# A change to a kernel

A Trainium2 kernel in raw Bass. Each change is traced through the code before it is run; then its result is given, and at the end why.

## The inputs

From the reference program:

~~~python
kernel_name = 'mk_prb_d4_jaxref_r8_775e81'
~~~

The reference program's inputs, by name, type and shape:

~~~text
L0_attn_inputs: float32 [16, 256, 128]
L0_attn_W_in: float32 [128, 512]
L0_attn_K_conv: float32 [4, 1, 256]
L0_attn_b_conv: float32 [256]
L0_attn_W_x: float32 [128, 96]
L0_attn_W_dt: float32 [64, 256]
L0_attn_b_dt: float32 [256]
L0_attn_A_log: float32 [256, 16]
L0_attn_D: float32 [256]
L0_attn_W_out: float32 [256, 128]
L0_attn_b_out: float32 [128]
L0_ffn_norm_weight: float32 [128]
L0_ffn_router_weight: float32 [16, 128]
L0_ffn_router_bias: float32 [16]
L0_ffn_fc1_weight: float32 [12, 512, 128]
L0_ffn_fc1_bias: float32 [12, 512]
L0_ffn_fc2_weight: float32 [12, 128, 512]
L0_ffn_fc2_bias: float32 [12, 128]
L0_ffn_constant_vectors: float32 [2, 128]
L1_attn_Wq: float32 [128, 128]
L1_attn_bq: float32 [128]
L1_attn_Wk: float32 [128, 128]
L1_attn_bk: float32 [128]
L1_attn_Wv: float32 [128, 128]
L1_attn_bv: float32 [128]
L1_attn_Wo: float32 [128, 128]
L1_attn_bo: float32 [128]
L1_ffn_w1: float32 [8, 352, 128]
L1_ffn_w2: float32 [8, 128, 352]
L1_ffn_w3: float32 [8, 352, 128]
L1_ffn_new_w1: float32 [1, 352, 128]
L1_ffn_new_w2: float32 [1, 128, 352]
L1_ffn_new_w3: float32 [1, 352, 128]
L1_ffn_gate_weight: float32 [8, 128]
L1_ffn_new_gate_weight: float32 [1, 128]
L1_ffn_gate_bias: float32 [1]
L2_attn_w_qkv: float32 [128, 384]
L2_attn_b_qkv: float32 [384]
L2_attn_a_q: float32 [8, 16]
L2_attn_b_q: float32 [16, 8]
L2_attn_a_v: float32 [8, 16]
L2_attn_b_v: float32 [16, 8]
L2_attn_w_proj: float32 [128, 128]
L2_attn_b_proj: float32 [128]
L2_ffn_ln_g: float32 [128]
L2_ffn_ln_b: float32 [128]
L2_ffn_attn_w: float32 [128, 128]
L2_ffn_attn_b: float32 [128]
L2_ffn_gate_w: float32 [128, 8]
L2_ffn_w1: float32 [8, 128, 512]
L2_ffn_b1: float32 [8, 512]
L2_ffn_w2: float32 [8, 512, 128]
L2_ffn_b2: float32 [8, 128]
L2_ffn_next_w: float32 [128, 128]
L2_ffn_next_b: float32 [128]
L3_attn_ln_g: float32 [128]
L3_attn_ln_b: float32 [128]
L3_attn_W_in: float32 [128, 640]
L3_attn_b_in: float32 [640]
L3_attn_W_out: float32 [256, 128]
L3_attn_b_out: float32 [128]
L3_attn_gamma_q: float32 [128]
L3_attn_beta_q: float32 [128]
L3_attn_gamma_k: float32 [128]
L3_attn_beta_k: float32 [128]
L3_ffn_wg: float32 [128, 8]
L3_ffn_w1: float32 [8, 128, 512]
L3_ffn_b1: float32 [8, 512]
L3_ffn_w2: float32 [8, 512, 128]
L3_ffn_b2: float32 [8, 128]
~~~

## The kernel

This version passes the check below. Parts that the changes do not touch are left out, as marked.

~~~python
from collections import namedtuple
from contextlib import ExitStack, contextmanager
import concourse.bass as bass
from concourse import mybir
F32 = mybir.dt.float32
BF16 = mybir.dt.bfloat16
I32 = mybir.dt.int32
ALU = mybir.AluOpType
ACT = mybir.ActivationFunctionType
AX_X = mybir.AxisListType.X
P = 128
D = 128
BATCH, T = 16, 256
N = BATCH * T
NT = N // P
QT = T // P
# ... lines 17 to 20 left out
ROW, ID, WEIGHT, BLANKS = D + 2, D, D + 1, 4
TAKEN = -1e30
EXP_CENTRE = 2e-6
DI, DS, DTR, TAPS = 256, 16, 64, 4
DC = DI // P
E0, CAP0, F0, FIRST_MLP0 = 16, 512, 512, 4
# ... lines 27 to 32 left out
FC = F0 // P
# ... lines 34 to 36 left out
    def __init__(self, eng, sem, base=0):
        self.eng, self.sem, self.base, self.n = eng, sem, base, 0
# ... lines 39 to 43 left out
    def step(self, ins):
        self.add(ins)
        self.wait()
@contextmanager
def section(nc, title, *names):
    sems = [nc.alloc_semaphore(f"{title}_{n}") for n in names]
    with ExitStack() as ctx:
        def sb(name, shape, dt=F32):
            return ctx.enter_context(nc.sbuf_tensor(f"{title}_{name}", shape, dt))
# ... lines 53 to 55 left out
def rows(ap):
    return ap.rearrange("p a b -> p (a b)")
def setup(nc, g, t, x_in):
    with section(nc, "setup", "filled", "consts") as s, nc.Block() as block:
# ... lines 60 to 66 left out
        def _(pool):
            for b, v in ((g.ident, 0.0), (g.ident_b, 0.0), (g.ones_b, 1.0), (g.before, 0.0),
# ... lines 69 to 75 stand in the diff
                nc.gpsimd.affine_select(out=b[:], in_=b[:], compare_op=ALU.not_equal, fill=1.0, base=0,
                                        pattern=[[-1, P]], channel_multiplier=1).then_inc(s.consts, 1)
            nc.gpsimd.affine_select(out=g.before[:], in_=g.before[:], compare_op=ALU.is_ge, fill=1.0, base=0,
                                    pattern=[[-1, P]], channel_multiplier=1).then_inc(s.consts, 1)
            pool.wait_ge(s.consts, 4)
def mark_rows(nc, g, marked, k, w):
    nc.gpsimd.iota(g.xn_row[:, :, ID].bitcast(I32), pattern=[[P, NT]], base=k * N, channel_multiplier=1,
                   allow_small_or_imprecise_dtypes=True).then_inc(marked, 1)
    nc.gpsimd.tensor_copy(g.xn_row[:, :, WEIGHT], w).then_inc(marked, 1)
# ... lines 85 to 300 left out
def mamba_front(nc, g, t, u, gate_d, delta, bc_d, r, disp, ybuf, scattered, f):
    SHIFTS = ((1, 0), (0, -1), (2, 1), (3, 2))
    AT_COUNT, AT_SIGMOID = 3, 3
    CH = 512
# ... lines 305 to 316 stand in the diff
        b_dt = s.sb("b_dt", [P, DC])
        dtx = s.sb("dtx", [P, 2, CH])
        bc = s.sb("bc", [W, 2, CH])
        with ExitStack() as early:
            job = routing(nc, g, s, lambda name, shape, dt=F32: early.enter_context(
                nc.sbuf_tensor(f"route0_{name}", shape, dt)), t, "route0", E0, 2, CAP0, FIRST_MLP0, r, banks=(4, 5),
                scale=r.r2[:])
# ... lines 324 to 335 left out
        with nc.Block() as block:
            @block.sync
            def _(sp):
                for dst, src in ((w_dt_in, "m_w_dt_in"), (w_bc, "m_w_bc"), (w_dt, "m_w_dt"), (b_dt, "m_b_dt")):
                    sp.dma_start(dst[:], t[src]).then_inc(s.delta_in, 16)
# ... lines 341 to 351 stand in the diff
                for b in range(BATCH):
                    sp.wait_ge(s.gate_ready, b + 1)
# ... lines 354 to 356 left out
                for ch in range(BESIDE, NCH):
                    store_rows(ch)
# ... lines 359 to 375 stand in the diff
                    x = g.xn_t[:, cols(ch)]
                    if ch == 0:
                        pe.wait_ge(s.delta_in, 64)
                    elif ch == BESIDE + 1:
                        pe.wait_ge(s.act_done, BATCH)
                    else:
                        pe.wait_ge(s.dtx_done, before(ch) + 1)
                        pe.wait_ge(s.bc_done, before(ch) + 1)
                    nc.tensor.matmul(g.ps[:, dt_bank(ch), :], w_dt_in[:], x, start=True, stop=True)
                    nc.tensor.matmul(g.ps[0:W, bc_bank(ch), :], w_bc[:], x, start=True,
                                     stop=True).then_inc(s.dt_ready, 1)
# ... lines 387 to 396 left out
                for b in range(BATCH):
                    p, at = b % 2, b * T
# ... lines 399 to 424 left out
            def _(act):
# ... lines 426 to 428 left out
                def exponent(ch):
                    act.wait_ge(s.abs_done, ch + 1)
                    nc.scalar.activation(e[:, :, cols(ch)], e[:, :, cols(ch)], ACT.Exp,
                                         scale=-1.0).then_inc(s.exp_done, 1)
# ... lines 433 to 468 left out
            def _(dve):
                def take(ch):
# ... lines 471 to 474 left out
                    nc.vector.tensor_copy(dtx[:, ch % 2], g.ps[:, dt_bank(ch), :]).then_inc(s.dtx_done, 1)
                    nc.vector.tensor_copy(bc[:, ch % 2], g.ps[0:W, bc_bank(ch), :]).then_inc(s.bc_done, 1)
                def give(ch):
                    dve.wait_ge(s.z_ready, ch + 1)
# ... lines 479 to 481 left out
                    ins.then_inc(s.zb_done, 1)
                def finish(ch):
                    dve.wait_ge(s.ln_done, ch + 1)
# ... lines 485 to 497 stand in the diff
                take(BESIDE)
                take(BESIDE + 1)
# ... lines 500 to 509 left out
                finish(NCH - 1)
def mamba_scan(nc, g, t, u, gate_d, delta, bc_d, disp, ybuf, r, scattered, f):
    TT = 2 * T
    NB = N // TT
    NQ = NB * DS
    NU = NQ * DC
# ... lines 516 to 522 stand in the diff
    TURN, UP0, UP1, DOWN0, DOWN1 = 0, 2, 4, 6, 7
# ... lines 524 to 536 stand in the diff
        du = s.sb("du", [P, 2, DC, TT])
        b_rows = s.sb("b_rows", [P, HELD, TT])
        c_rows = s.sb("c_rows", [P, HELD, TT])
        hc = s.sb("hc", [P, RING, TT])
# ... lines 541 to 556 stand in the diff
        def first(ap):
            return ap.rearrange("p (k t) -> p k t", t=T)[:, :, 0]
        def inner(ap):
            return ap.rearrange("p (k t) -> p k t", t=T)[:, :, 1:T]
# ... lines 561 to 573 stand in the diff
                def load_gate(b):
                    if b >= 1:
                        sp.wait_ge(s.yg_ready, b * DC)
                    sp.dma_start(gate[:], gate_d[:, :, span(b)]).then_inc(s.gate_in, 16)
                def load_b(q):
                    if q >= NQ:
                        return
                    b, n = divmod(q, DS)
                    if q >= HELD:
                        sp.wait_ge(s.bu_made, (q - HELD + 1) * DC)
                    sp.dma_start(b_rows[:, q % HELD], bc_d[:, n, span(b)].to_broadcast([P, TT])).then_inc(b_in[q % HELD], 16)
                def load_c(q):
                    if q >= NQ:
                        return
                    b, n = divmod(q, DS)
                    if q >= HELD:
                        sp.wait_ge(s.hc_ready, (q - HELD + 1) * DC)
                    sp.dma_start(c_rows[:, q % HELD], bc_d[:, DS + n, span(b)].to_broadcast([P, TT])
                                 ).then_inc(c_in[q % HELD], 16)
                def load_weights(e):
                    if e >= 2:
# ... lines 595 to 608 stand in the diff
                load_gate(0)
                load_weights(0)
                load_weights(1)
                for q in range(NQ):
                    b, n = divmod(q, DS)
                    load_b(q + HELD)
# ... lines 615 to 630 stand in the diff
            def _(pool):
                nc.gpsimd.memset(exp_centre[:], EXP_CENTRE).then_inc(s.zeroed, 1)
# ... lines 633 to 649 stand in the diff
                    b, n = divmod(q, DS)
                    if n == 0:
                        pool.wait_ge(s.du_ready, (b + 1) * DC)
                    pool.wait_ge(b_in[q % HELD], (q // HELD + 1) * 16)
                    for c in range(DC):
                        i = q * DC + c
                        if i >= AHEAD:
                            pool.wait_ge(s.scan_done, i - AHEAD + 1)
                        nc.gpsimd.tensor_tensor(bu[:, i % AHEAD], b_rows[:, q % HELD], du[:, b % 2, c],
                                                ALU.mult).then_inc(s.bu_made, 1)
# ... lines 660 to 669 stand in the diff
                    if b >= 1:
# ... lines 671 to 674 left out
                def sum_states(i):
                    q, c = divmod(i, DC)
                    pe.wait_ge(s.hc_ready, i + 1)
                    nc.tensor.matmul(g.ps[:, Y_BANK[c], :], g.ident[:], hc[:, i % RING], start=False,
                                     stop=(q % DS == DS - 1)).then_inc(s.sum_done, 1)
                def project(b, k):
                    if k == 0:
# ... lines 682 to 694 stand in the diff
                        if e is None:
                            continue
                        pe.wait_ge(s.act_done, (e + 1) * FC)
                        i = 2 * half + part
                        out = g.ps[:, E1_BANK, i * D:(i + 1) * D]
                        for f in range(FC):
# ... lines 701 to 703 left out
                        if i == CT - 1:
                            ins.then_inc(s.y_ready, 1)
                    for half, offset in ((0, UP0), (1, UP1)):
# ... lines 707 to 709 left out
                        if half == 0 and part == 0:
                            pe.wait_ge(ew_in[e % 2], (e // 2 + 1) * 16)
                            pe.wait_ge(s.xt_ready, e + 1)
                        if half == 0 and part == 1 and e >= 1:
                            pe.wait_ge(s.y_out, e)
                        if half == 1:
                            pe.wait_ge(s.act_done, e * FC + part + 1)
                        f = 2 * half + part
                        nc.tensor.matmul(g.ps[:, (E0_BANK, E1_BANK)[part], :], ew[:, e % 2, f * P:(f + 1) * P], ext[:],
# ... lines 719 to 729 stand in the diff
                    b, n = divmod(q, DS)
# ... lines 731 to 737 left out
                    sum_states(2 * q)
# ... lines 739 to 744 stand in the diff
            @block.scalar
            def _(act):
                act.wait_ge(s.zeroed, 1)
                def decay(i):
                    q, c = divmod(i, DC)
                    b, n = divmod(q, DS)
                    if i >= RING:
                        act.wait_ge(s.hc_ready, i - RING + 1)
                    nc.scalar.copy(first(g.ps[:, DA + i % RING, :]), g.zeros[:, 0:2])
                    nc.scalar.activation(inner(g.ps[:, DA + i % RING, :]), inner(delta[:, c, span(b)]), ACT.Exp,
                                         scale=a_neg[:, c, n:n + 1], bias=exp_centre[:]).then_inc(s.da_ready, 1)
# ... lines 756 to 758 left out
                def expert(q):
                    e = phase(q, A_TURN)
                    if e is not None:
                        act.wait_ge(s.turned, e + 1)
                        if e >= 1:
                            act.wait_ge(s.h_ready, e * FC)
                        nc.scalar.copy(ext[:], g.ps[:, E0_BANK, :]).then_inc(s.xt_ready, 1)
                    for half, offset in ((0, A_UP0), (1, A_UP1)):
                        e = phase(q, offset)
                        if e is None:
                            continue
                        for f, at in ((2 * half, E0_BANK), (2 * half + 1, E1_BANK)):
                            act.wait_ge(s.h_ready, e * FC + f + 1)
                            if e >= 1 and f == 0:
                                act.wait_ge(s.y_ready, e)
# ... lines 774 to 789 stand in the diff
                for q in range(NQ):
                    b, n = divmod(q, DS)
                    decay(2 * q)
# ... lines 793 to 811 stand in the diff
                v = nc.vector
                def unit(i):
                    q, c = divmod(i, DC)
                    dve.wait_ge(s.da_ready, i + 1)
                    dve.wait_ge(s.bu_made, i + 1)
                    states = g.ps[:, DA + i % RING, :]
# ... lines 818 to 820 left out
                    if c == 0:
                        dve.wait_ge(c_in[q % HELD], (q // HELD + 1) * 16)
                    if i >= RING:
                        dve.wait_ge(s.sum_done, i - RING + 1)
                    v.tensor_tensor(hc[:, i % RING], states, c_rows[:, q % HELD], ALU.mult).then_inc(s.hc_ready, 1)
                def gated(b, c):
                    dve.wait_ge(s.sum_done, ((b + 1) * DS - 1) * DC + c + 1)
                    if c == 0:
                        dve.wait_ge(s.gate_in, (b + 1) * 16)
                        if b >= 1:
                            dve.wait_ge(s.o_ready, b * PIECES)
                    v.tensor_tensor(yg[:, c], g.ps[:, Y_BANK[c], :], gate[:, c], ALU.mult).then_inc(s.yg_ready, 1)
# ... lines 833 to 849 stand in the diff
                    if b >= 1 and n == 0:
                        gated(b - 1, 0)
# ... lines 852 to 870 stand in the diff
def scatter(nc, pool, done, src, disp, r, top, tiles=range(NT)):
    for i in tiles:
        for k in range(top):
            pool.indirect_dma_start(disp, bass.IndirectOffsetOnAxis(ap=r.scat_i[:, k, i:i + 1], axis=0),
# ... lines 875 to 880 stand in the diff
    biased = title in ("route0", "route1")
    bias = r.bias if title == "route0" else sb("bias", [P, E])
    rev = sb("rev", [P, E])
    lg = sb("lg", [P, NT, E])
    p = sb("p", [P, NT, E])
    tmp = sb("tmp", [P, NT, E])
# ... lines 887 to 890 left out
    rm = sb("rm", [P, K, NT])
# ... lines 892 to 896 left out
    slot = sb("slot", [P, K, NT])
    keep = sb("keep", [P, K, NT])
    scat = sb("scat", [P, K, NT])
# ... lines 900 to 907 left out
    token = sb("token", [P, NT])
    far = sb("far", [P, K, NT])
# ... lines 910 to 918 left out
        ch = chosen[:].rearrange("p t e -> p (t e)")
# ... lines 920 to 982 left out
    def vector_place(dve):
# ... lines 984 to 1013 left out
        else:
# ... lines 1015 to 1019 left out
            if first:
                kept = far
                c.step(v.scalar_tensor_tensor(out=far[:], in0=rm[:], scalar=float(E - first), in1=keep[:],
                                              op0=ALU.is_le, op1=ALU.mult))
            c.step(v.scalar_tensor_tensor(out=scat[:], in0=kept[:], scalar=-OUT_OF_RANGE, in1=slot[:],
# ... lines 1025 to 1042 stand in the diff
                c.step(v.tensor_scalar(val[:], val[:], 0.5, 0.5, ALU.mult, ALU.add))
            c.step(v.tensor_tensor(val[:], val[:], keep[:], ALU.mult))
            if K == 1:
                c.step(v.tensor_copy(r.w[:], val[:]))
            else:
                c.step(v.tensor_tensor(sm[:], val[:, 0, :], val[:, 1, :], ALU.add))
                c.step(v.scalar_tensor_tensor(out=sm[:], in0=sm[:], scalar=0.0, in1=sm[:],
# ... lines 1050 to 1055 stand in the diff
                       allow_small_or_imprecise_dtypes=True).then_inc(s.r_iota, 1)
        nc.gpsimd.iota(jot[:], pattern=[[1, TILES1]], base=0, channel_multiplier=0,
                       allow_small_or_imprecise_dtypes=True).then_inc(s.r_iota, 1)
        nc.gpsimd.iota(token[:], pattern=[[P, NT]], base=0, channel_multiplier=1,
                       allow_small_or_imprecise_dtypes=True).then_inc(s.r_iota, 1)
# ... lines 1061 to 1079 left out
def grouped(nc, g, s, sb, disp, ybuf, r, w13, w2):
# ... lines 1081 to 1088 left out
    x_in, stored = (s.x_in0, s.x_in1), (s.stored0, s.stored1)
    def load_tokens(sp, j):
        sp.dma_start(xin[:, j % 2, :], disp[j * P:(j + 1) * P, :]).then_inc(x_in[j % 2], 16)
# ... lines 1092 to 1105 left out
        def transpose(j):
            if j >= NJ:
                return
            pe.wait_ge(x_in[j % 2], (j // 2 + 1) * 16)
            if j >= 4:
                pe.wait_ge(s.y_out, j - 3)
            nc.tensor.transpose(g.ps[:, 4 * (j % 2), 0:P], xin[:, j % 2, :], g.ident[:]).then_inc(s.turned, 1)
# ... lines 1113 to 1218 left out
        r.rows_i = c.enter_context(nc.sbuf_tensor("rows1", [P, 2, NT], I32))
        r.scat_i = c.enter_context(nc.sbuf_tensor("places1", [P, 2, NT], I32))
        r.w = c.enter_context(nc.sbuf_tensor("w1", [P, 2, NT], F32))
        r.tile_e = c.enter_context(nc.sbuf_tensor("tile_e", [1, TILES1], I32))
        disp = nc.dram_tensor("disp1", (TILES1 * P, D), F32, kind="Internal").ap()
        ybuf = nc.dram_tensor("ybuf1", (TILES1 * P, D), F32, kind="Internal").ap()
# ... lines 1225 to 1227 left out
        r.scattered, r.weights_in = m.scattered, m.weights_in
# ... lines 1229 to 1248 left out
def layer3(nc, g, t, out):
    with ExitStack() as c:
        r = Names()
        r.rows_i = c.enter_context(nc.sbuf_tensor("rows3", [P, 1, NT], I32))
        r.scat_i = c.enter_context(nc.sbuf_tensor("places3", [P, 1, NT], I32))
        r.w = c.enter_context(nc.sbuf_tensor("w3", [P, 1, NT], F32))
        disp = nc.dram_tensor("disp3", (E3 * CAP3, ROW), F32, kind="Internal").ap()
        ybuf = nc.dram_tensor("ybuf3", (N, D), F32, kind="Internal").ap()
        r.r2 = c.enter_context(nc.sbuf_tensor("factor3", [P, NT], F32))
        r.row = None
        gated_and_experts(nc, g, t, out, disp, ybuf, r)
def gated_and_experts(nc, g, t, out, disp, ybuf, r):
    EC = EG // P
    STEPS = 4 * BATCH
    CUTS = ((0, 3), (3, 2))
    NC = E3 * len(CUTS)
    CT, WIDE = CAP3 // P, 3 * P
    W2, B1, B2, WN = FC * P, 2 * FC * P, 2 * FC * P + FC, 2 * FC * P + FC + D
    FIRST = 31
    HELD = 3
    GRP = 4
    NGRP = NT // GRP
# ... lines 1271 to 1288 left out
        ex_in, ew_in, stored = (s.ex_in0, s.ex_in1, s.ex_in2), (s.ew_in0, s.ew_in1), (s.stored0, s.stored1)
# ... lines 1290 to 1302 left out
        xs = s.sb("xs", [P, 4, QT, D])
# ... lines 1304 to 1311 left out
        at = s.sb("at", [P, QT, T])
        gt = s.sb("gt", [P, EC, T])
        exin = s.sb("exin", [P, HELD, CT, ROW])
        ext = s.sb("ext", [P, 2, WIDE])
        eht = s.sb("eht", [P, 2, FC, WIDE])
        eyo = s.sb("eyo", [P, 2, CUTS[0][1], D])
        gb = s.sb("gb", [P, NT, D])
        gathered = s.sems[len(ROUTE):len(ROUTE) + NGRP]
# ... lines 1320 to 1325 left out
        def combined_at(step):
            return [j for j in range(NGRP) if combine_step(j) == step]
# ... lines 1328 to 1330 left out
                def load_weights(e):
                    sp.wait_ge(s.y_out, 2 * e - 2)
                    sp.dma_start(ew[:, e % 2], t["f3_packed"][e]).then_inc(ew_in[e % 2], 16)
                def load_tokens(e):
                    if e >= HELD:
                        for p in range(2):
                            sp.wait_ge(stored[p], landed(p, e - HELD + 1))
                    sp.dma_start(exin[:, e % HELD], disp[e * CAP3:(e + 1) * CAP3, :].rearrange("(t p) d -> p t d", p=P)
                                 ).then_inc(ex_in[e % HELD], 16)
# ... lines 1340 to 1650 left out
                def combine(j):
                    dve.wait_ge(s.f_taken, (j + 1) * GRP // QT)
                    dve.wait_ge(gathered[j], 16)
                    for i in range(j * GRP, (j + 1) * GRP):
                        vv.scalar_tensor_tensor(out=g.x[:, i, :], in0=gb[:, i, :], scalar=r.w[:, 0, i:i + 1],
                                                in1=g.x[:, i, :], op0=ALU.mult, op1=ALU.add).then_inc(s.combined, 1)
# ... lines 1657 to 1682 left out
def projections(nc, g, s, sb, w, b, q_parts, k_parts, early_load):
    CH = 512
    NCH = N // CH
# ... lines 1686 to 1689 left out
    stored = (s.p_stored0, s.p_stored1, s.p_stored2, s.p_stored3)
    def sync(sp):
        for ch in range(NCH):
# ... lines 1693 to 1703 left out
        for ch in range(NCH - PB, NCH):
# ... lines 1705 to 1707 left out
        for ch in range(NCH):
# ... lines 1709 to 1737 left out
        for ch in range(NCH):
# ... lines 1739 to 1763 left out
        for ch in range(NCH):
# ... lines 1765 to 1772 left out
def attention(nc, g, title, prologue, project, wv, bv, wo, bo, q_parts, k_parts, causal, scale, moe=None, disp=None,
# ... lines 1774 to 1778 left out
    RING = 4
    BUFS = 4
    KR, KM = 48, 50
    HR = P // 2
    W = 3 * P if causal else 2 * T
    LOADS = 12 * 16
    OT0, OT1, BACK, TURN, VALUES, OUT = 2, 3, 4, 5, 6, 7
# ... lines 1786 to 1789 left out
    GRP = 4
    NGRP = NT // GRP
    NCH = N // 512
# ... lines 1793 to 1817 left out
        gathered = s.sems[:NGRP]
# ... lines 1819 to 1875 left out
            gb = s.sb("gb", [P, NT, D])
# ... lines 1877 to 2265 left out
    job.products, job.tensor, job.first, job.last = product, tensor, first, last
# ... lines 2267 to 2275 left out
def dense_experts(nc, g, s, sb, t):
    MB, RUN = 2, N // 2 // E2
    C = MB * RUN
    CT = C // P
# ... lines 2280 to 2293 left out
    xs = sb("xs", [P, E2, CT, D])
# ... lines 2295 to 2304 left out
    def load_weights(sp, e):
        sp.dma_start(w[:, e % 2], t["f2_packed"][e]).then_inc(w_in[e % 2], 16)
# ... lines 2307 to 2462 left out
    job.root, job.variance, job.factor = root, variance, factor
    return job
# ... lines 2465 to 2479 stand in the diff
        r.row = t["f0_norm"].to_broadcast([P, D])
        r.bias = l.enter_context(nc.sbuf_tensor("router_bias0", [P, E0], F32))
# ... lines 2482 to 2484 left out
        f.a_neg = l.enter_context(nc.sbuf_tensor("a_neg", [P, DC, DS], F32))
# ... lines 2486 to 2506 left out
def program(nc, t, out):
    with ExitStack() as ctx:
        def sb(name, shape, dt=F32):
            return ctx.enter_context(nc.sbuf_tensor(name, shape, dt))
        g = Names()
        g.ps = ctx.enter_context(nc.psum_tensor("banks", [P, 8, 512], F32))
        g.x = sb("x_tok", [P, NT, D])
        g.xn_row = sb("xn_tok", [P, NT, ROW])
        g.xn = g.xn_row[:, :, 0:D]
        g.xn_t = sb("xn_t", [P, N])
        g.ident = sb("ident", [P, P])
        g.ident_b = sb("ident_b", [P, P], BF16)
        g.ones_b = sb("ones_b", [P, P], BF16)
        g.before = sb("before", [P, P], BF16)
        g.ones_row = sb("ones_row", [1, P])
        g.zeros = sb("zeros", [P, 512])
# ... lines 2523 to 2533 left out
def layouts(i):
    import numpy as np
    def c(a):
        return np.ascontiguousarray(a)
# ... lines 2538 to 2552 left out
    def pack(w1, b1, w2, b2):
        w1, b1, w2, b2 = (np.asarray(a) for a in (w1, b1, w2, b2))
        e, _, f = w1.shape
        return c(np.concatenate([
            w1, w2.reshape(e, f // P, P, D).transpose(0, 2, 1, 3).reshape(e, P, -1),
            b1.reshape(e, f // P, P).transpose(0, 2, 1), np.broadcast_to(b2[:, None, :], (e, P, D))], axis=2))
    o["f0_norm_col"] = cols(i["L0_ffn_norm_weight"])
# ... lines 2560 to 2566 stand in the diff
                        for k in ("w1", "w2", "w3", "gate_weight"))
    o["f1_gate"] = c(gate.T)
    o["f1_gate_b"] = c(np.concatenate([np.zeros(E1 - 1, np.float32), np.asarray(i["L1_ffn_gate_bias"])])[None, :])
    o["f1_w13"] = c(np.concatenate([w1.transpose(2, 0, 1), w3.transpose(2, 0, 1)], axis=2))
# ... lines 2571 to 2623 left out
~~~

## The check

Each version is built for the chip and then run in the instruction-level simulator with its race detector on. The run must end, and the outputs must be finite and agree with the reference within bounds. A version can fail by a data race, a semaphore race, a deadlock, NaN or inf, wrong values, a read of memory that it has not written, or a refusal by the build. The simulator fills memory that was never written with NaN and refuses most reads of bytes that still belong to an earlier tile.

## Change 1, to the kernel above

~~~diff
--- before.py
+++ after.py
@@ -69,7 +69,8 @@
                          (g.ones_row, 1.0), (g.zeros, 0.0)):
                 nc.gpsimd.memset(b[:], v).then_inc(s.filled, 1)
             nc.gpsimd.memset(g.blank[:], 0.0).then_inc(s.filled, 1)
-            pool.wait_ge(s.filled, 7)
+            nc.gpsimd.memset(g.xn_row[:, :, D:ROW], 0.0).then_inc(s.filled, 1)
+            pool.wait_ge(s.filled, 8)
             nc.gpsimd.iota(g.blank[:, :, ID].bitcast(I32), pattern=[[0, BLANKS]], base=2 * N, channel_multiplier=0,
                            allow_small_or_imprecise_dtypes=True).then_inc(s.consts, 1)
             for b in (g.ident, g.ident_b):
@@ -305,12 +306,12 @@
     NCH = N // CH
     W = 2 * DS
     FROM, BESIDE = 6, 5
-    NEAR = (E0 - FIRST_MLP0) * CAP0
     with section(nc, "front", *ROUTE, "xz_ready", "gate_ready", "gate_out0", "gate_out1", "act_done", "biased",
-                 "b_out_in", "near_in", "delta_in", "dt_ready", "dtx_done", "z_ready", "zb_done", "bc_done",
+                 "marked", "const_added", "b_out_in", "rows_set", "delta_in", "dt_ready", "dtx_done", "z_ready", "zb_done", "bc_done",
                  "bc_out0", "bc_out1", "abs_done", "exp_done", "ln_done", "delta_done", "neg_a") as s:
         gate = s.sb("gate", [P, 2, DC, T])
         b_out = s.sb("b_out", [P, D])
+        consts = s.sb("consts", [P, 2, D])
         w_dt_in = s.sb("w_dt_in", [P, P])
         w_bc = s.sb("w_bc", [P, W])
         w_dt = s.sb("w_dt", [P, DI])
@@ -341,11 +342,10 @@
                 sp.dma_start(b_out[:], t["m_b_out"].to_broadcast([P, D])).then_inc(s.b_out_in, 16)
                 for dst, src in ((f.a_neg, "m_a_log"), (f.d_col, "m_d"), (f.w_out, "m_w_out")):
                     sp.dma_start(dst[:], t[src]).then_inc(f.scan_in, 16)
-                for i in range(2):
-                    sp.dma_start(ybuf[NEAR + i:NEAR + i + 1, :], t["f0_const"][1 - i:2 - i, :]).then_inc(s.near_in, 16)
-                sp.dma_start(ybuf[NEAR + 2:NEAR + 2 + N, :].rearrange("(t p) d -> p t d", p=P),
-                             g.xn[:]).then_inc(s.near_in, 16)
-                sp.dma_start(ybuf[NEAR + 2 + N:NEAR + 3 + N, :], g.zeros[0:1, 0:D]).then_inc(s.near_in, 16)
+                sp.dma_start(consts[:], t["f0_const"].to_broadcast([P, 2, D])).then_inc(s.b_out_in, 16)
+                for k in range(2):
+                    sp.dma_start(ybuf[k * N:(k + 1) * N, :].rearrange("(t p) d -> p t d", p=P),
+                                 g.xn[:]).then_inc(s.rows_set, 16)
                 def store_rows(ch):
                     sp.wait_ge(s.bc_done, ch + 1)
                     sp.dma_start(bc_d[0, :, cols(ch)], bc[:, ch % 2]).then_inc(bc_out[ch % 2], 16)
@@ -359,17 +359,21 @@
                 for p in range(2):
                     sp.wait_ge(gate_out[p], BATCH // 2 * 16)
                     sp.wait_ge(bc_out[p], NCH // 2 * 16)
-                sp.wait_ge(s.near_in, 64)
+                sp.wait_ge(s.rows_set, 32)
             @block.gpsimd
             def _(pool):
                 job.gpsimd(pool)
+                mark_choice(nc, g, s.marked, 0)
+                pool.wait_ge(s.marked, 1)
                 pool.wait_ge(s.r_placed, 1)
                 for i in range(SCATTERED_IN_FRONT):
-                    if i < SCATTERED_IN_FRONT - NCH + 1:
-                        pool.wait_ge(s.act_done, min(BATCH, 3 + 5 * i // 8))
-                    else:
-                        pool.wait_ge(s.ln_done, i - (SCATTERED_IN_FRONT - NCH))
-                    scatter(nc, pool, scattered, g.xn, disp, r, 2, range(i, i + 1))
+                    pool.wait_ge(s.act_done, min(BATCH, 3 + i // 2))
+                    for n in (2 * i, 2 * i + 1):
+                        if n == NT:
+                            pool.wait_ge(scattered, NT * 16)
+                            mark_choice(nc, g, s.marked, 1)
+                            pool.wait_ge(s.marked, 2)
+                        scatter_choice(nc, pool, scattered, disp, g, r, n)
             @block.tensor
             def _(pe):
                 def chunk(ch):
@@ -485,13 +489,22 @@
                     d = delta[:, :, cols(ch)]
                     nc.vector.scalar_tensor_tensor(out=d, in0=d, scalar=0.0, in1=e[:, :, cols(ch)],
                                                    op0=ALU.max, op1=ALU.add).then_inc(s.delta_done, 1)
+                def add_consts(j, tiles):
+                    for i in tiles:
+                        nc.vector.scalar_tensor_tensor(out=g.x[:, i, :], in0=consts[:, j, :], scalar=r.const_w[:, j, i:i + 1],
+                                                       in1=g.x[:, i, :], op0=ALU.mult,
+                                                       op1=ALU.add).then_inc(s.const_added, 1)
                 job.vector(dve)
-                dve.wait_ge(s.b_out_in, 16)
+                dve.wait_ge(s.b_out_in, 32)
                 nc.vector.tensor_tensor(g.x[:], g.x[:], b_out[:, None, :].to_broadcast([P, NT, D]),
                                         ALU.add).then_inc(s.biased, 1)
+                dve.wait_ge(s.biased, 1)
                 dve.wait_ge(s.delta_in, 64)
                 take(0)
                 for ch in range(1, BESIDE):
+                    if ch == 3:
+                        dve.wait_ge(s.const_added, NT)
+                    add_consts((ch - 1) // 2, range((ch - 1) % 2 * NT // 2, ((ch - 1) % 2 + 1) * NT // 2))
                     give(ch - 1)
                     take(ch)
                 give(BESIDE - 1)
@@ -516,7 +529,7 @@
     DA, E0_BANK, BO, E1_BANK = 0, 4, 5, 7
     Y_BANK = (3, 6)
     PIECES = TT // P
-    RING, HELD, AHEAD = 3, 4, 6
+    RING, HELD, AHEAD, HELD_X = 3, 4, 6, 4
     NE, CT = E0 - FIRST_MLP0, CAP0 // P
     W2, B1, B2, WN = FC * P, 2 * FC * P, 2 * FC * P + FC, 2 * FC * P + FC + D
     FIRST, SPACING = NT - SCATTERED_IN_FRONT + 3, 6
@@ -524,13 +537,15 @@
     A_TURN, A_UP0, A_UP1 = 2, 4, 6
     GRP, SLOTS = 4, 4
     NGRP = NT // GRP
-    Q_GATHER = FIRST + SPACING * (NE - 1) + 11
-    Q_LAST = NQ - 3
-    names = [f"gathered{j}" for j in range(NGRP)]
+    RESULT = DOWN1 + 5
+    Q_LOAD = FIRST + SPACING * (NE - 1) + RESULT + 4
+    Q_WEIGH, EACH = Q_LOAD + 2, 3
+    JOINED = NB - 2
+    names = [f"rows_in{j}" for j in range(NGRP)]
     with section(nc, "scan", *names, "skip_made", "zeroed", "du_ready", "bu_made",
                  "da_ready", "scan_done", "hc_ready", "sum_done", "yg_ready", "o_ready", "o_taken",
-                 "gate_in", "b_in0", "b_in1", "b_in2", "b_in3", "c_in0", "c_in1", "c_in2", "c_in3", "ew_in0", "ew_in1", "ex_in0", "ex_in1", "turned", "xt_ready", "h_ready",
-                 "act_done", "y_ready", "y_out", "stored", "weighted0", "weighted1", "combined") as s:
+                 "gate_in", "b_in0", "b_in1", "b_in2", "b_in3", "c_in0", "c_in1", "c_in2", "c_in3", "ew_in0", "ew_in1", "ex_in0", "ex_in1", "ex_in2", "ex_in3", "turned", "xt_ready", "h_ready",
+                 "act_done", "y_ready", "y_out", "stored", "weighted", "joined", "x_taken") as s:
         a_neg, d_col, w_out = f.a_neg, f.d_col, f.w_out
         d_diag = s.sb("d_diag", [P, DC, P])
         exp_centre = s.sb("exp_centre", [P, 1])
@@ -541,16 +556,16 @@
         yg = s.sb("yg", [P, DC, TT])
         gate = s.sb("gate", [P, DC, TT])
         ew = s.sb("ew", [P, 2, WN])
-        exin = s.sb("exin", [P, 2, CT, D])
+        exin = s.sb("exin", [P, HELD_X, CT, ROW])
         ext = s.sb("ext", [P, CAP0])
         eht = s.sb("eht", [P, FC, CAP0])
         eyo = s.sb("eyo", [P, CT, D])
         free = g.xn_t[:].rearrange("p (k t) -> p k t", t=TT)
         bu = free[:, 0:AHEAD]
         gb = g.xn[:].rearrange("p (j k i) d -> p j k i d", j=SLOTS, k=2)
-        gathered = s.sems[:NGRP]
-        weighted, weighted_bank = (s.weighted0, s.weighted1), (E0_BANK, E1_BANK)
-        ew_in, ex_in = (s.ew_in0, s.ew_in1), (s.ex_in0, s.ex_in1)
+        rows_in = s.sems[:NGRP]
+        join_bank = (E0_BANK, E1_BANK)
+        ew_in, ex_in = (s.ew_in0, s.ew_in1), (s.ex_in0, s.ex_in1, s.ex_in2, s.ex_in3)
         b_in, c_in = (s.b_in0, s.b_in1, s.b_in2, s.b_in3), (s.c_in0, s.c_in1, s.c_in2, s.c_in3)
         def span(b):
             return slice(b * TT, (b + 1) * TT)
@@ -561,13 +576,12 @@
         def phase(q, offset):
             e, rest = divmod(q - FIRST - offset, SPACING)
             return e if rest == 0 and 0 <= e < NE else None
-        def due(q):
-            if q < Q_GATHER:
-                return 0
-            return min(2 * NT, -(-(q - Q_GATHER + 1) * 2 * NT // (Q_LAST - 4 - Q_GATHER)))
-        def combined_at(q):
-            return range(due(q - 3) // (2 * GRP), due(q - 2) // (2 * GRP)) if 0 <= q < NQ else range(0)
-        last_groups = range(due(NQ - 3) // (2 * GRP), NGRP)
+        def weighted_at(q):
+            j, rest = divmod(q - Q_WEIGH, EACH)
+            return (j, rest) if 0 <= j < NGRP and rest < 2 else None
+        def joined_at(q):
+            j, rest = divmod(q - Q_WEIGH - 3, EACH)
+            return j if rest == 0 and 0 <= j < JOINED else None
         with nc.Block() as block:
             @block.sync
             def _(sp):
@@ -595,14 +609,17 @@
                         sp.wait_ge(s.y_ready, e - 1)
                     sp.dma_start(ew[:, e % 2], t["f0_packed"][e]).then_inc(ew_in[e % 2], 16)
                 def load_tokens(e):
-                    if e >= 2:
-                        sp.wait_ge(s.turned, e - 1)
-                    sp.dma_start(exin[:, e % 2], disp[e * CAP0:(e + 1) * CAP0, :].rearrange("(t p) d -> p t d", p=P)
-                                 ).then_inc(ex_in[e % 2], 16)
-                def store_result(e):
-                    sp.wait_ge(s.y_out, e + 1)
-                    sp.dma_start(ybuf[e * CAP0:(e + 1) * CAP0, :].rearrange("(t p) d -> p t d", p=P),
-                                 eyo[:]).then_inc(s.stored, 16)
+                    if e >= HELD_X:
+                        sp.wait_ge(s.stored, (e - HELD_X + 1) * CT * 16)
+                    sp.dma_start(exin[:, e % HELD_X], disp[e * CAP0:(e + 1) * CAP0, :].rearrange("(t p) d -> p t d", p=P)
+                                 ).then_inc(ex_in[e % HELD_X], 16)
+                def load_rows(j):
+                    if j >= SLOTS:
+                        sp.wait_ge(s.joined, j - SLOTS + 1)
+                    for k in range(2):
+                        at = k * N + j * GRP * P
+                        sp.dma_start(gb[:, j % SLOTS, k], ybuf[at:at + GRP * P, :].rearrange("(t p) d -> p t d", p=P)
+                                     ).then_inc(rows_in[j], 16)
                 for q in range(HELD):
                     load_b(q)
                     load_c(q)
@@ -615,16 +632,21 @@
                     load_c(q + HELD)
                     if q == FIRST - 2:
                         sp.wait_ge(scattered, 2 * NT * 16)
-                        load_tokens(0)
-                        load_tokens(1)
-                    e = phase(q, TURN + 1)
+                        for e in range(HELD_X):
+                            load_tokens(e)
+                    e = phase(q, DOWN1 + 2)
                     if e is not None and e + 2 < NE:
-                        load_tokens(e + 2)
-                    e = phase(q, DOWN1 + 2)
-                    if e is not None:
-                        store_result(e)
-                        if e + 2 < NE:
-                            load_weights(e + 2)
+                        load_weights(e + 2)
+                    e = phase(q, RESULT + 4)
+                    if e is not None and e + HELD_X < NE:
+                        load_tokens(e + HELD_X)
+                    if q == Q_LOAD:
+                        sp.wait_ge(s.stored, NE * CT * 16)
+                        for j in range(SLOTS):
+                            load_rows(j)
+                    j = joined_at(q - 1)
+                    if j is not None and j + SLOTS < NGRP:
+                        load_rows(j + SLOTS)
                     if b >= 1 and n == 2:
                         load_gate(b)
             @block.gpsimd
@@ -633,17 +655,12 @@
                 def inputs(b, c):
                     nc.gpsimd.tensor_tensor(du[:, b % 2, c], delta[:, c, span(b)], u[:, c, span(b)],
                                             ALU.mult).then_inc(s.du_ready, 1)
-                def fetch(n):
-                    i, k = divmod(n, 2)
-                    j = i // GRP
-                    if n == 0:
-                        pool.wait_ge(s.stored, NE * 16)
-                    if n % (2 * GRP) == 0 and j >= SLOTS:
-                        for choice in range(2):
-                            pool.wait_ge(weighted[choice], j - SLOTS + 1)
-                    pool.indirect_dma_start(gb[:, j % SLOTS, k, i % GRP, :], None, ybuf,
-                                            bass.IndirectOffsetOnAxis(ap=r.rows_i[:, k, i:i + 1], axis=0),
-                                            bounds_check=ybuf.shape[0] - 1, oob_is_err=False).then_inc(gathered[j], 16)
+                def give_back(e, i):
+                    if i == 0:
+                        pool.wait_ge(s.y_out, e + 1)
+                    place = exin[:, e % HELD_X, i, ID:ID + 1].bitcast(I32)
+                    pool.indirect_dma_start(ybuf, bass.IndirectOffsetOnAxis(ap=place, axis=0), eyo[:, i, :], None,
+                                            bounds_check=ybuf.shape[0] - 1, oob_is_err=False).then_inc(s.stored, 16)
                 for c in range(DC):
                     inputs(0, c)
                 for q in range(NQ):
@@ -660,10 +677,12 @@
                     if n in (5, 9) and b + 1 < NB:
                         inputs(b + 1, (n - 5) // 4)
                     if q < NT - SCATTERED_IN_FRONT:
-                        i = SCATTERED_IN_FRONT + q
-                        scatter(nc, pool, scattered, g.xn, disp, r, 2, range(i, i + 1))
-                    for n in range(due(q - 1), due(q)):
-                        fetch(n)
+                        for m in range(2):
+                            scatter_choice(nc, pool, scattered, disp, g, r, 2 * (SCATTERED_IN_FRONT + q) + m)
+                    for i in range(CT):
+                        e = phase(q, RESULT + i)
+                        if e is not None:
+                            give_back(e, i)
             @block.tensor
             def _(pe):
                 def skip_term(b, c):
@@ -682,13 +701,30 @@
                         pe.wait_ge(s.yg_ready, (b + 1) * DC)
                         if b >= 1:
                             pe.wait_ge(s.o_taken, b)
-                        if b == NB - 1:
-                            pe.wait_ge(s.combined, 2 * NGRP)
+                        if b >= JOINED:
+                            pe.wait_ge(s.weighted, 2 * (b + 1))
                     out = g.ps[:, BO, k * D:(k + 1) * D]
                     for c in range(DC):
                         nc.tensor.matmul(out, yg[:, c, k * P:(k + 1) * P], w_out[:, c, :], start=(c == 0), stop=False)
-                    nc.tensor.matmul(out, g.ident[:], g.x[:, b * PIECES + k, :], start=False,
-                                     stop=True).then_inc(s.o_ready, 1)
+                    ins = nc.tensor.matmul(out, g.ident[:], g.x[:, b * PIECES + k, :], start=False, stop=(b < JOINED))
+                    if b >= JOINED:
+                        for m in range(2):
+                            ins = nc.tensor.matmul(out, g.ident[:], gb[:, b % SLOTS, m, k, :], start=False, stop=(m == 1))
+                    ins.then_inc(s.o_ready, 1)
+                def join(j):
+                    pe.wait_ge(s.weighted, 2 * (j + 1))
+                    pe.wait_ge(s.o_taken, j + 1)
+                    if j == 0:
+                        pe.wait_ge(s.y_out, NE)
+                        pe.wait_ge(s.act_done, NE * FC)
+                    if j >= 2:
+                        pe.wait_ge(s.x_taken, j - 1)
+                    out = g.ps[:, join_bank[j % 2], :]
+                    nc.tensor.matmul(out, g.ident[:], rows(g.x[:, j * GRP:(j + 1) * GRP, :]), start=True, stop=False)
+                    for m in range(2):
+                        ins = nc.tensor.matmul(out.rearrange("p (i d) -> p i d", d=D), g.ident[:], gb[:, j % SLOTS, m],
+                                               start=False, stop=(m == 1))
+                    ins.then_inc(s.joined, 1)
                 def expert(q, part):
                     for half, offset in ((0, DOWN0), (1, DOWN1)):
                         e = phase(q, offset)
@@ -719,11 +755,11 @@
                                          start=True, stop=True).then_inc(s.h_ready, 1)
                     e = phase(q, TURN)
                     if e is not None and part == 1:
-                        pe.wait_ge(ex_in[e % 2], (e // 2 + 1) * 16)
+                        pe.wait_ge(ex_in[e % HELD_X], (e // HELD_X + 1) * 16)
                         if e >= 1:
                             pe.wait_ge(s.act_done, e * FC)
                         for i in range(CT):
-                            ins = nc.tensor.transpose(g.ps[:, E0_BANK, i * P:(i + 1) * P], exin[:, e % 2, i, :],
+                            ins = nc.tensor.transpose(g.ps[:, E0_BANK, i * P:(i + 1) * P], exin[:, e % HELD_X, i, 0:D],
                                                       g.ident[:])
                         ins.then_inc(s.turned, 1)
                 for q in range(NQ):
@@ -739,6 +775,9 @@
                     if b >= 1 and 2 <= n < 2 + PIECES:
                         project(b - 1, n - 2)
                     expert(q, 1)
+                    j = joined_at(q)
+                    if j is not None:
+                        join(j)
                 sum_states(NU - 1)
                 for k in range(PIECES):
                     project(NB - 1, k)
@@ -774,16 +813,15 @@
                             nc.scalar.activation(eht[:, f, :], g.ps[:, at, :], ACT.Gelu,
                                                  bias=ew[:, e % 2, B1 + f:B1 + f + 1]).then_inc(s.act_done, 1)
                 def weigh(j, k):
-                    act.wait_ge(gathered[j], 2 * GRP * 16)
-                    if j == 0:
-                        act.wait_ge(s.y_out, NE)
-                    else:
-                        act.wait_ge(s.combined, 2 * (j - 1) + k + 1)
+                    if k == 0:
+                        act.wait_ge(rows_in[j], 2 * 16)
                     for i in range(GRP):
-                        ins = nc.scalar.activation(g.ps[:, weighted_bank[k], i * D:(i + 1) * D],
-                                                   gb[:, j % SLOTS, k, i, :], ACT.Copy,
-                                                   scale=r.w[:, k, j * GRP + i:j * GRP + i + 1])
-                    ins.then_inc(weighted[k], 1)
+                        row = gb[:, j % SLOTS, k, i, :]
+                        ins = nc.scalar.activation(row, row, ACT.Copy, scale=r.w[:, k, j * GRP + i:j * GRP + i + 1])
+                    ins.then_inc(s.weighted, 1)
+                def take_joined(j):
+                    act.wait_ge(s.joined, j + 1)
+                    nc.scalar.copy(rows(g.x[:, j * GRP:(j + 1) * GRP, :]), g.ps[:, join_bank[j % 2], :]).then_inc(s.x_taken, 1)
                 def skip_scale(c):
                     nc.scalar.activation(d_diag[:, c, :], g.ident[:], ACT.Copy,
                                          scale=d_col[:, c:c + 1]).then_inc(s.skip_made, 1)
@@ -793,19 +831,15 @@
                     if q == 0:
                         for c in range(DC):
                             skip_scale(c)
-                    for j in combined_at(q - 1):
-                        weigh(j, 1)
                     decay(2 * q + 1)
                     if b >= 1 and n == 2 + PIECES:
                         take_out(b - 1)
                     expert(q)
-                    for j in combined_at(q):
-                        weigh(j, 0)
-                for j in combined_at(NQ - 1):
-                    weigh(j, 1)
-                for j in last_groups:
-                    for k in range(2):
-                        weigh(j, k)
+                    if weighted_at(q):
+                        weigh(*weighted_at(q))
+                    j = joined_at(q - 1)
+                    if j is not None:
+                        take_joined(j)
                 take_out(NB - 1)
             @block.vector
             def _(dve):
@@ -833,17 +867,9 @@
                 def take_result(e):
                     dve.wait_ge(s.y_ready, e + 1)
                     if e >= 1:
-                        dve.wait_ge(s.stored, e * 16)
+                        dve.wait_ge(s.stored, e * CT * 16)
                     v.tensor_tensor(eyo[:], g.ps[:, E1_BANK, :].rearrange("p (t d) -> p t d", d=D),
                                     ew[:, e % 2, None, B2:B2 + D].to_broadcast([P, CT, D]), ALU.add).then_inc(s.y_out, 1)
-                def combine(j, k):
-                    dve.wait_ge(weighted[k], j + 1)
-                    n = 2 * j + k
-                    if n:
-                        dve.wait_ge(s.combined, n)
-                    dve.wait_ge(s.o_taken, min((j + 1) * GRP // PIECES, NB - 1))
-                    xs = rows(g.x[:, j * GRP:(j + 1) * GRP, :])
-                    v.tensor_tensor(xs, g.ps[:, weighted_bank[k], :], xs, ALU.add).then_inc(s.combined, 1)
                 for q in range(NQ):
                     b, n = divmod(q, DS)
                     unit(2 * q)
@@ -852,19 +878,9 @@
                     e = phase(q, DOWN1 + 1)
                     if e is not None:
                         take_result(e)
-                    for j in combined_at(q - 1):
-                        combine(j, 0)
                     unit(2 * q + 1)
                     if b >= 1 and n == 0:
                         gated(b - 1, 1)
-                    for j in combined_at(q - 1):
-                        combine(j, 1)
-                for j in combined_at(NQ - 1):
-                    for k in range(2):
-                        combine(j, k)
-                for j in last_groups:
-                    for k in range(2):
-                        combine(j, k)
                 for c in range(DC):
                     gated(NB - 1, c)
 SCATTERED_IN_FRONT = 28
@@ -875,6 +891,13 @@
                                     src[:, i, :], None, bounds_check=disp.shape[0] - 1,
                                     oob_is_err=False).then_inc(done, 16)
 ROUTE = ("r_in", "r_iota", "r_step", "r_shift", "r_exp", "r_chosen", "r_pos", "r_placed", "r_done")
+def mark_choice(nc, g, marked, k):
+    nc.gpsimd.iota(g.xn_row[:, :, ID].bitcast(I32), pattern=[[P, NT]], base=k * N, channel_multiplier=1,
+                   allow_small_or_imprecise_dtypes=True).then_inc(marked, 1)
+def scatter_choice(nc, pool, done, disp, g, r, n):
+    k, i = divmod(n, NT)
+    pool.indirect_dma_start(disp, bass.IndirectOffsetOnAxis(ap=r.scat_i[:, k, i:i + 1], axis=0), g.xn_row[:, i, :], None,
+                            bounds_check=disp.shape[0] - 1, oob_is_err=False).then_inc(done, 16)
 def routing(nc, g, s, sb, t, title, n_exp, top, cap, first, r, banks=(1, 2), scale=None):
     E, K = n_exp, top
     LB, (POS, TOT) = 7, banks
@@ -1025,18 +1048,7 @@
                                           op0=ALU.mult, op1=ALU.add))
             c.step(v.tensor_scalar(r.scat_i[:], scat[:], OUT_OF_RANGE, None, ALU.add))
             dve.sem_inc(s.r_placed, 1)
-            if first:
-                c.step(v.tensor_tensor(slot[:], slot[:], far[:], ALU.mult))
-                c.step(v.tensor_scalar(scat[:], rm[:], float(E - 1), None, ALU.is_equal))
-                c.step(v.tensor_tensor(scat[:], scat[:], token[:, None, :].to_broadcast([P, K, NT]), ALU.mult))
-                c.step(v.scalar_tensor_tensor(out=scat[:], in0=rm[:], scalar=float((E - first) * cap - (E - first + 1)),
-                                              in1=scat[:], op0=ALU.add, op1=ALU.add))
-                c.step(v.tensor_scalar(far[:], rm[:], float(E), float(N - 1), ALU.is_equal, ALU.mult))
-                c.step(v.tensor_tensor(scat[:], scat[:], far[:], ALU.add))
-                c.step(v.scalar_tensor_tensor(out=scat[:], in0=rm[:], scalar=float(E - first + 1), in1=scat[:],
-                                              op0=ALU.is_ge, op1=ALU.mult))
-                c.step(v.tensor_tensor(r.rows_i[:], slot[:], scat[:], ALU.add))
-            else:
+            if not first:
                 c.step(v.tensor_tensor(r.rows_i[:], slot[:], keep[:], ALU.mult))
             if title == "route0":
                 dve.wait_ge(s.r_exp, 1)
@@ -1050,6 +1062,15 @@
                                               op0=ALU.is_le, op1=ALU.add))
                 c.step(v.reciprocal(sm[:], sm[:]))
                 c.step(v.tensor_tensor(r.w[:], val[:], sm[:, None, :].to_broadcast([P, K, NT]), ALU.mult))
+            if first:
+                for j in range(2):
+                    c.step(v.scalar_tensor_tensor(out=scat[:], in0=rm[:], scalar=float(E - 2 - j), in1=r.w[:],
+                                                  op0=ALU.is_equal, op1=ALU.mult))
+                    c.step(v.tensor_tensor(r.const_w[:, j, :], scat[:, 0, :], scat[:, 1, :], ALU.add))
+                c.step(v.tensor_scalar(far[:], rm[:], float(E - first), None, ALU.is_le))
+                c.step(v.scalar_tensor_tensor(out=far[:], in0=rm[:], scalar=float(E - 1), in1=far[:],
+                                              op0=ALU.is_equal, op1=ALU.add))
+                c.step(v.tensor_tensor(r.w[:], r.w[:], far[:], ALU.mult))
         dve.sem_inc(s.r_done, 1)
     def gpsimd(pool):
         nc.gpsimd.iota(rev[:], pattern=[[-1, E]], base=E, channel_multiplier=0,
@@ -2465,15 +2486,15 @@
 def layer0(nc, g, t, x_in):
     with ExitStack() as l:
         n = (E0 - FIRST_MLP0) * CAP0
-        disp = nc.dram_tensor("disp0", (n, D), F32, kind="Internal").ap()
-        ybuf = nc.dram_tensor("ybuf0", (n + 2 + N + 1, D), F32, kind="Internal").ap()
+        disp = nc.dram_tensor("disp0", (n, ROW), F32, kind="Internal").ap()
+        ybuf = nc.dram_tensor("ybuf0", (2 * N, D), F32, kind="Internal").ap()
         gate_d = nc.dram_tensor("gate0", (P, DC, N), F32, kind="Internal").ap()
         bc_d = nc.dram_tensor("states0", (1, 2 * DS, N), F32, kind="Internal").ap()
         m = l.enter_context(section(nc, "moe0", "scattered", "taps_in", "taps_scaled", "scan_in", "bias_in"))
         u = l.enter_context(nc.sbuf_tensor("u", [P, DC, N], F32))
         delta = l.enter_context(nc.sbuf_tensor("delta", [P, DC, N], F32))
         r = Names()
-        r.rows_i = l.enter_context(nc.sbuf_tensor("rows0", [P, 2, NT], I32))
+        r.const_w = l.enter_context(nc.sbuf_tensor("const_w0", [P, 2, NT], F32))
         r.scat_i = l.enter_context(nc.sbuf_tensor("places0", [P, 2, NT], I32))
         r.w = l.enter_context(nc.sbuf_tensor("w0", [P, 2, NT], F32))
         r.r2 = l.enter_context(nc.sbuf_tensor("factor0", [P, NT], F32))
@@ -2560,7 +2581,7 @@
     o["f0_norm"] = c(np.asarray(i["L0_ffn_norm_weight"])[None, :])
     o["f0_router"] = c(np.asarray(i["L0_ffn_router_weight"]).T)
     o["f0_router_b"] = c(np.asarray(i["L0_ffn_router_bias"])[None, :])
-    o["f0_const"] = c(np.asarray(i["L0_ffn_constant_vectors"]))
+    o["f0_const"] = c(np.asarray(i["L0_ffn_constant_vectors"])[None])
     o["f0_packed"] = pack(np.asarray(i["L0_ffn_fc1_weight"]).transpose(0, 2, 1), i["L0_ffn_fc1_bias"],
                           np.asarray(i["L0_ffn_fc2_weight"]).transpose(0, 2, 1), i["L0_ffn_fc2_bias"])
     w1, w2, w3, gate = (np.concatenate([np.asarray(i["L1_ffn_" + k]), np.asarray(i["L1_ffn_new_" + k])])
~~~

### Trace

1. Hunks in order.
 - Setup: Pool memset of `g.xn_row[:, :, D:ROW]`; wait 7→8.
 - Front names: `near_in` goes; `marked`, `const_added`, `rows_set` come; new `consts` [P,2,D].
 - Front sync: `consts` load on `b_out_in`; two copies of `g.xn` fill `ybuf` [2N, D].
 - Front Pool: `mark_choice`, then `scatter_choice` in choice-major order.
 - Front DVE: `add_consts` on `g.x`.
 - Scan: `HELD_X`=4 slots of `exin` with ROW columns; new schedule constants, semaphores and `rows_in`.
 - Scan sync: `store_result` goes; `load_rows` comes; waits on `stored`.
 - Scan Pool: `fetch` goes; `give_back` scatters `eyo` by ID.
 - Scan PE: `join` in banks 4 and 7; `project` adds `gb` for b≥6.
 - Scan ACT: `weigh` in place; `take_joined`. Scan DVE: `combine` goes.
 - Routing: `rows_i` goes for `first`; `const_w` and masked `r.w`. Layer 0: shapes of `disp`, `ybuf`, `f0_const`.

2. Setup. Seven memsets increment `filled` before, eight now, and the wait is 8. Columns 128 and 129 become 0.0, so a scattered 130-column row has a written WEIGHT column. Closed.

3. Routing values. `rev` is E−e, so a choice of expert e has rm = 16−e. The old code sent rm=13 to `f0_const[1]`, rm=14 to `f0_const[0]`, rm=15 to the token's own row, rm=16 to zeros. The new code gives j=0 on rm==14 and j=1 on rm==13, the same vectors. The mask is (rm≤12)+(rm==15), so experts 0, 2 and 3 get weight 0 in `r.w`. A choice dropped for capacity has `val*keep`=0, and its `ybuf` row holds finite `xn`. `const_w` is formed before the mask, and each operation is a `c.step`. `r.scat_i` is not rewritten after `r_placed`. Values agree.

4. `add_consts`. ch=1: j=0, tiles 0..15. ch=2: j=0, tiles 16..31. ch=3 waits `const_added`≥32, then j=1, tiles 0..15; ch=4 the rest. The first pass reads `g.x` after `dve.wait_ge(s.biased, 1)`. `consts` is guarded by `b_out_in`≥32, the full total of the two DMAs on it, so no partial count can meet the wait. The host array is [1,2,D], which broadcasts to [P,2,D]. Closed.

5. Front scatters. i=0..27 gives n=0..55. At i=16, n=32: Pool waits `scattered`≥512, which is exactly 32 scatters × 16, so every read of the ID column is over before `mark_choice(...,1)` rewrites it, and `marked`≥2 follows. The scan adds n=56..63, total 1024, the amount that sync waits for at q=FIRST−2=5. `act_done` is asked for at most min(16, 3+13)=16. The copies to `ybuf` read only columns 0..127, disjoint from the ID column, and `rows_set`≥32 ends them in the front block. Closed.

6. What fills the unused slots of `disp0`? An empty slot must carry an ID beyond 2N−1. `g.blank` carries ID `2 * N`, which `bounds_check=ybuf.shape[0] - 1` = 8191 would skip. The lines that fill `disp0` are left out, so neither their width nor their source can be judged; this remains an uncertainty and not a finding.

7. Schedule numbers. NB=8, NQ=128, NE=12, FIRST=7, SPACING=6, RESULT=12. Let Q=7+6e. `take_result(e)` is at Q+8; `give_back(e, 0..3)` at Q+12..Q+15; `load_tokens(e+4)` at Q+16. For e=11 the last give-back is q=88, and Q_LOAD=89. `weigh(j,0/1)` is at 91+3j and 92+3j, `join(j)` at 94+3j for j<6, `take_joined(j)` one trip later.

8. Does `take_result(e)` deadlock? At Q+8 DVE waits `stored`≥64e, and the last DMA of e−1 is issued by Pool at Q+9. Pool at Q+9 handles unit 2Q+19 and needs `scan_done`≥2Q+14. DVE has issued units up to 2Q+16 before that wait. Pool also needs the b row of Q+9, loaded by sync at Q+5; sync there needs `bu_made`≥2(Q+6), already met. Sync's earlier stop, `load_tokens(e+2)` at Q+4, needs `stored`≥64(e−1), issued by Pool by Q+3. No cycle.

9. Can different DMAs meet one `stored` wait? `give_back(e+1)` waits `y_out`≥e+2, and DVE makes that only after `stored`≥64(e+1). So DMAs of two experts never mix, and 64(e+1) is full for all four. The Trainium skill says a partial count does not tell which bytes have landed; here only full totals are waited for. It also covers `exin` reuse: `load_tokens(e+4)` waits `stored` for e, after the transposes (through `y_out`) and after the ID reads.

10. The removed `store_result` held `sp.wait_ge(s.y_out, e + 1)` just before `load_weights(e + 2)`. Does that load now overwrite `ew[:, e%2, B2:]` while DVE reads it in `take_result(e)`? The visible wait in `load_weights` is only `y_ready`≥e+1, which covers PE and not DVE. Sync at q=Q+9 has first passed `load_c(q + HELD)`, which waits `hc_ready`≥2(Q+10). Those increments come from DVE units up to 2Q+19, issued after `take_result(e)` at Q+8. The skill calls the DVE queue strict FIFO, so that count implies the bias read is over. The largest such q is 7+54+9=70, so `load_c` never returns early at 74<128. The order survives indirectly.

11. `give_back` operands. The index is [P,1] int32 of `exin`, loaded before PE's wait on `ex_in`, with the chain turned → `y_ready` → `y_out` → Pool. The source `eyo[:, i, :]` is protected by `stored` before the next `take_result`. IDs k·N+token are unique. The prefill of `ybuf` finished in the previous block. Closed.

12. `load_rows`. At q=89 sync waits `stored`≥12·4·16=768, then overwrites `g.xn`; all scatters ended at q=5's wait. Groups 4..7 are loaded at q=95, 98, 101, 104 after `joined`≥1..4. Each group has its own `rows_in[j]` with total 32, and `weigh` waits 32. Sync at q=95 waits for PE's join at 94, which needs `weighted`≥2 from ACT's q=92 and nothing from later sync loads. No cycle.

13. Banks. `join(0)` waits `y_out`≥12 and `act_done`≥48, so DVE and ACT have left banks 4 and 7. From j=2, `x_taken`≥j−1 frees the bank. ACT gives `take_joined(j−2)` at 89+3j, before PE's 94+3j. Each output is 512 fp32, one bank; start and stop are one group of three. `o_taken`≥j+1 orders the x of group j: for j=5, `take_out(5)` is at q=102 and the join at 109.

14. Tail. `project(6)` at q=114 waits `weighted`≥14 (ACT q=110); `project(7)` needs 16 (q=113). `gb` slots 2 and 3 hold groups 6 and 7, whose load waited on joins 2 and 3. PIECES=GRP=4, so block b and group b cover the same tokens. Each group is added once. Closed.

15. Space. `exin` grows from 4096 to 8320 bytes per partition and `consts` adds 1024. The visible scan total is about 193,000 bytes against roughly 212,992. No pressure is visible.

16. Weighing. Every traced wait is reachable with full totals, and the arithmetic matches. The riskiest access is the reload of `ew` without the old `y_out` wait, closed by `sp.wait_ge(s.hc_ready, (q - HELD + 1) * DC)` in `load_c`. The open item is the unseen fill of `disp0` at its new width, where a mismatch would be refused by the build. The forecast is a pass.

Verdict before the run: it passes the check (chance of passing: 77 in 100).

### Result

The version passed the check.

## Why change 1 passed

A near version read memory that it had not written, or went out of bounds:

~~~text
RuntimeError: Attempt to read data for sbuf tensor xn_tok (id: 7) accessed memory that's partially uninitialized
~~~

From that version to this one:

~~~diff
--- before.py
+++ after.py
@@ -70,5 +70,6 @@
                 nc.gpsimd.memset(b[:], v).then_inc(s.filled, 1)
             nc.gpsimd.memset(g.blank[:], 0.0).then_inc(s.filled, 1)
-            pool.wait_ge(s.filled, 7)
+            nc.gpsimd.memset(g.xn_row[:, :, D:ROW], 0.0).then_inc(s.filled, 1)
+            pool.wait_ge(s.filled, 8)
             nc.gpsimd.iota(g.blank[:, :, ID].bitcast(I32), pattern=[[0, BLANKS]], base=2 * N, channel_multiplier=0,
                            allow_small_or_imprecise_dtypes=True).then_inc(s.consts, 1)
~~~

The easiest place to break was the widened scatter source. `scatter_choice` sends `g.xn_row[:, i, :]`, all 130 columns. In layer 0, `mark_choice` writes only the ID column, 128, whereas `mark_rows` writes both ID and WEIGHT. Column 129 therefore needs another writer before the first scatter.

The line that supplies it is `nc.gpsimd.memset(g.xn_row[:, :, D:ROW], 0.0)`. It makes an eighth increment of `s.filled`, and `pool.wait_ge(s.filled, 8)` waits for all eight in the setup block, before the front's iota and scatters.

The near version differs only in lacking that memset and waiting for 7. Its run stopped on a read of `xn_tok` that was "partially uninitialized". The message names the tensor but not the instruction. The likely reader is the first `scatter_choice`, with columns 0 to 127 and ID written and WEIGHT not.

The rule comes from the check and the message: a scatter's source may not cover bytes that were never written, even if no printed layer 0 line uses the value. The printed expert code takes `0:D` for the transposes and `ID:ID + 1` for the return address.

The other new orders hold by full counts, such as `scattered` at 512 before the second marking and `stored` at 768 before `load_rows`.

On a chip. No chip run of this version is shown, and a pass in the simulator leaves that open.

The trace in hindsight. The forecast was right. Step 2 decided it: eight memsets, a wait of 8, and a written WEIGHT column under the 130-column scatter. The near run confirms that this line was needed. Step 16 instead ranked the `ew` reload as riskiest; its closing count, `hc_ready` of 2(Q+10), recounts correctly.



Step 6 rested on left-out lines that fill `disp0`. The pass settles, for this check, the doubt about their width and the blank IDs. Step 15 used only a visible total, and the build settles that space sufficed.

To carry over. When a transfer is widened from the data columns to a whole row with tag columns, list the writer of every added column before the first transfer. A helper that marks only one tag column leaves the other unwritten.
